# A change to a kernel

A Trainium2 kernel in raw Bass. Each change is traced through the code before it is run; then its result is given, and at the end why.

## The inputs

From the reference program:

~~~python
kernel_name = 'mk_seq_postln_d1_jaxref_r8_22b9d2'
_drawn_inputs = setup_inputs
def setup_inputs(seed: int=0):
    np.random.seed(seed)
    _w = jnp.asarray
    def _L0_attn_setup():
        import jax, jax.numpy as jnp
        import numpy as np
        B, S, E, H = (8, 128, 128, 16)
        EPS = 0.001
        key = jax.random.key(seed)
        ks = jax.random.split(key, 5)
        x = jax.random.normal(ks[0], (B, S, E), dtype=jnp.float32)
        Wq = jax.random.normal(ks[1], (E, E), dtype=jnp.float32) * 0.02
        Wk = jax.random.normal(ks[2], (E, E), dtype=jnp.float32) * 0.02
        Wv = jax.random.normal(ks[3], (E, E), dtype=jnp.float32) * 0.02
        rel_table = jax.random.normal(ks[4], (2 * S - 1, H), dtype=jnp.float32) * 0.02
        gamma = jnp.ones((E,), dtype=jnp.float32)
        beta = jnp.zeros((E,), dtype=jnp.float32)
        return {'x': x, 'Wq': Wq, 'Wk': Wk, 'Wv': Wv, 'rel_table': rel_table, 'gamma': gamma, 'beta': beta}
    _L0_attn_in = _L0_attn_setup()
    def _L0_ffn_setup():
        import jax, jax.numpy as jnp
        import numpy as np
        TOP_K = 4
        key = jax.random.key(seed)
        ks = jax.random.split(key, 5)
        B, T, D = (2, 128, 128)
        P, PD = (32, 32)
        return {'x': jax.random.normal(ks[0], (B, T, D), dtype=jnp.float32), 'hasher_w': jax.random.normal(ks[1], (PD, D), dtype=jnp.float32) * 0.03, 'keys': jax.random.normal(ks[2], (P, PD), dtype=jnp.float32) * 0.1, 'values_down': jax.random.normal(ks[3], (P, D, PD), dtype=jnp.float32) * 0.01, 'values_up': jax.random.normal(ks[4], (P, PD, D), dtype=jnp.float32) * 0.01, 'scale': jnp.full((1,), 0.1, dtype=jnp.float32)}
    _L0_ffn_in = _L0_ffn_setup()
    _d = {'L0_attn_x': _L0_attn_in['x'], 'L0_attn_Wq': _L0_attn_in['Wq'], 'L0_attn_Wk': _L0_attn_in['Wk'], 'L0_attn_Wv': _L0_attn_in['Wv'], 'L0_attn_rel_table': _L0_attn_in['rel_table'], 'L0_attn_gamma': _L0_attn_in['gamma'], 'L0_attn_beta': _L0_attn_in['beta'], 'L0_ffn_hasher_w': _L0_ffn_in['hasher_w'], 'L0_ffn_keys': _L0_ffn_in['keys'], 'L0_ffn_values_down': _L0_ffn_in['values_down'], 'L0_ffn_values_up': _L0_ffn_in['values_up'], 'L0_ffn_scale': _L0_ffn_in['scale']}
    _x0 = _d['L0_attn_x']
    _d['L0_attn_x'] = jax.random.normal(jax.random.fold_in(jax.random.key(seed), 1), (4, 512, 128), dtype=_x0.dtype)
    del _x0
    return _d
def setup_inputs(seed=0):
    import zlib
    import numpy as np
    out = dict(_drawn_inputs(seed))
    spreads = {'L0_attn_gamma': (1.0, 0.2), 'L0_attn_beta': (0.0, 0.1)}
    factors = {'L0_attn_Wq': 8.0,
     'L0_attn_Wk': 8.0,
     'L0_ffn_hasher_w': 42.005,
     'L0_ffn_keys': 41.407,
     'L0_ffn_values_down': 44.173,
     'L0_ffn_values_up': 40.714}
    for name, (base, spread) in spreads.items():
        noise = np.random.default_rng([zlib.crc32(name.encode()), seed]).standard_normal(out[name].shape)
        drawn = base * np.exp(spread * noise) if base else spread * noise
        out[name] = jnp.asarray(drawn.astype(out[name].dtype))
    for name, factor in factors.items():
        out[name] = (out[name] * factor).astype(out[name].dtype)
    return out
~~~

## The kernel

This version passes the check below. Parts that the changes do not touch are left out, as marked.

~~~python
import concourse.bass as bass
from concourse import mybir
from contextlib import ExitStack
def bass_postln_attention_product_key_ffn(nc, x, w_q, w_k, w_v, rel_table, gamma, beta,
                                          hasher_w, keys, values_down, values_up, ffn_scale, out):
    F32, BF16 = mybir.dt.float32, mybir.dt.bfloat16
    ALU, ACT, AX = mybir.AluOpType, mybir.ActivationFunctionType, mybir.AxisListType
    B, S, E = x.shape
    H = rel_table.shape[1]
    D = E // H
    P = 128
    C = S // P
    J = 4
    G = H // J
    U = G * C
    NE, PD = keys.shape
    NJ = P // PD
    FJ = NE // NJ
    PAIRS, HALF_TILE = G // 2, 16
    TOPK = 4
    PARTS = 3
# ... lines 22 to 24 left out
    LEAD = 7
    EARLY = (LEAD - 1) * C
    HPB = S // H
    LAST = rel_table.shape[0] - 1
    NWIN = S
    TILE = 32
    EPS_ATTENTION, EPS_LN = 1e-3, 1e-5
    FILLER, MARK = -3.0e38, 3.0e38
    def constant_from(h):
        return min(max(-(-(LAST - S + HPB + HPB * h) // HPB), 0), H)
    CG = sum(constant_from((g + 1) * J - 1) == 0 for g in range(G))
# ... lines 36 to 39 left out
    with ctx:
# ... lines 41 to 44 left out
        def sem(name):
            return ctx.enter_context(nc.semaphore(name))
        ident, ident_bf = sb("ident", [P, P]), sb("ident_bf", [P, P], BF16)
        minus_half = sb("minus_half", [P, C])
        wq_sb, wk_sb, wv_sb = sb("wq_sb", [P, E]), sb("wk_sb", [P, E]), sb("wv_sb", [P, E])
        gamma_sb, beta_sb = sb("gamma_sb", [P, E]), sb("beta_sb", [P, E])
        hasher_sb, keys_sb, keys_t = sb("hasher_sb", [PD, E]), sb("keys_sb", [NE, PD]), sb("keys_t", [PD, NE])
        sim_w = sb("sim_w", [P, NE])
# ... lines 53 to 55 left out
        rel_win = sb("rel_win", [P, NWIN // P, P])
        rel_t = sb("rel_t", [P, NWIN])
        x_sb = sb("x_sb", [P, B, C, E])
        parts = sb("parts", [P, B, 2, PARTS, S], BF16)
        resid = sb("resid", [P, 2, 2, S])
        v_all = sb("v_all", [P, C, H, B, D])
# ... lines 62 to 64 left out
        shift_parts = sb("shift_parts", [P, P // (J * C), J * C], BF16)
# ... lines 66 to 71 left out
        bias_t = sb("bias_t", [P, 2, S])
        bias_v = sb("bias_v", [P, C, H, B, D])
# ... lines 74 to 78 left out
        x1, x1_t = sb("x1", [P, 2, C, E]), sb("x1_t", [P, S])
        sim, top, taken = sb("sim", [P, C, NE + 8 - TOPK]), sb("top", [P, C, 8]), sb("taken", [P, C, 8])
        sdiff, sexp = sb("sdiff", [P, C, NE]), sb("sexp", [P, C, NE])
        marked, wexp = sb("marked", [P, C, NE + 8 - TOPK]), sb("wexp", [P, C, NE])
        wsum, winv = sb("wsum", [P, C]), sb("winv", [P, C])
        w_tok, w_res = sb("w_tok", [P, C, NE]), sb("w_res", [P, C, NE])
        w_parts, w_t = sb("w_parts", [P, C, PARTS, NE], BF16), sb("w_t", [PARTS * NE, S], BF16)
        spread = sb("spread", [PARTS * NE, FJ, NJ, PD], BF16)
        w_rows = sb("w_rows", [P, FJ, S])
        tanh_sb = sb("tanh_sb", [P, 3, S])
        hid = sb("hid", [P, FJ, S])
        y, y_out = sb("y", [P, C, E]), sb("y_out", [P, C, E])
        st_ps = pb("st_ps", [P, 3, S])
        sm_ps = pb("sm_ps", [P, 2, S])
        ov_ps = pb("ov_ps", [P, S])
        mi_ps = pb("mi_ps", [P, S])
        si_ps = pb("si_ps", [P, S])
        parts_dram = nc.dram_tensor("parts_dram", [B, 2, PARTS * D, H, S], BF16, kind="Internal").ap()
        rel_dram = nc.dram_tensor("rel_dram", [NWIN + P // H, H], F32, kind="Internal").ap()
# ... lines 98 to 104 stand in the diff
        high_made, resid_made, v_copied = sem("high_made"), sem("resid_made"), sem("v_copied")
        first_mid, first_split, mid_made, low_made = sem("first_mid"), sem("first_split"), sem("mid_made"), sem("low_made")
        last_copied, last_resid = sem("last_copied"), sem("last_resid")
        first_written = sem("first_written")
        parts_written = [sem(f"parts_written{b}") for b in range(B)]
        stack_loaded = [sem(f"stack_loaded{g}") for g in range(G)]
        shift_loaded = [sem(f"shift_loaded{g}") for g in range(G)]
        table_mm, table_copied = sem("table_mm"), sem("table_copied")
        bias_mm, bias_copied, bias_turned, bias_kept = (
            sem("bias_mm"), sem("bias_copied"), sem("bias_turned"), sem("bias_kept"))
        scores_ready, probs_ready, pv_done = sem("scores_ready"), sem("probs_ready"), sem("pv_done")
        sm_ready, max_ready = sem("sm_ready"), sem("max_ready")
        shift_chain, shift_split = sem("shift_chain"), sem("shift_split")
        v_ready, o_copied, rsum_ready = sem("v_ready"), sem("o_copied"), sem("rsum_ready")
        xb_ready = sem("xb_ready")
        misc_ready, misc_done, hidden_made = sem("misc_ready"), sem("misc_done"), sem("hidden_made")
        side_ready, side_done = sem("side_ready"), sem("side_done")
        dve_step, pool_step, act_step = sem("dve_step"), sem("pool_step"), sem("act_step")
        spread_made, w_split, w_chain = sem("spread_made"), sem("w_split"), sem("w_chain")
        tail_spread, tail_copied = sem("tail_spread"), sem("tail_copied")
        tail_made, late_step, late_pool = sem("tail_made"), sem("late_step"), sem("late_pool")
        tail_down, tail_normed = sem("tail_down"), sem("tail_normed")
        tail_up, tail_y, half_made = sem("tail_up"), sem("tail_y"), sem("half_made")
        weighed, tail_weighed = sem("weighed"), sem("tail_weighed")
        y_made, y_stored = sem("y_made"), sem("y_stored")
# ... lines 130 to 160 left out
        def here(n, attention, experts, more, late):
            if n in SPREAD and not attention:
                return False
            return (late if n[:2] == "up" else attention if n in OWN else experts) and (more or n != "shift0")
        def jobs_at(kind, u):
            table = {SECOND: SECOND_JOBS, LAST_ONE: LAST_JOBS, TAIL: TAIL_JOBS}.get(kind, JOBS)
            return table.get(u, ([], []))
# ... lines 168 to 203 left out
        POOL_STEPS = ["bias", "aeps", "acentre", "apow", "ascale", "gamma", "resid", "beps", "bcentre", "bpow",
# ... lines 205 to 217 left out
        ACT_TAIL = ["tanh0", "sexp"] + [f"tanh{j}" for j in TAIL_DOWN[1:]]
        def act_at(f, name):
            return f * len(ACT_STEPS) + ((ACT_TAIL if f == B - 1 else ACT_STEPS).index(name) + 1)
        def turned_bank(b):
            return [st_ps[:, 0, :], ov_ps[:, :], sm_ps[:, 0, :], sm_ps[:, 1, :]][b]
        def qk_bank(b, a):
            return [(st_ps[:, 1, :], st_ps[:, 2, :]), (mi_ps[:, :], si_ps[:, :])][b % 2][a]
        def v_bank(b):
            return [st_ps[:, 0, :], ov_ps[:, :]][b % 2]
# ... lines 227 to 233 stand in the diff
            return t == 0
        def apart(engine):
            engine.sem_inc(waits_met, 1)
        def rounds(engine, round_):
            for t, kind in enumerate(KINDS[:-1]):
                round_(t, *kind)
        def half_of(rows, half):
            return rows[half * (S // 2):(half + 1) * (S // 2)].rearrange("(c p) e -> p c e", p=P)
        block = ctx.enter_context(nc.Block())
        @block.sync
        def _(sp):
            def load_slice(t, g):
                if not is0(t):
                    sp.wait_ge(scores_ready, (t - 1) * (J * U) + J * C * (g + 1))
                    apart(sp)
                for a, stack in enumerate((q_stack, k_stack)):
                    rows = [[H * S, PARTS * D], [0, PARTS]] if a == 0 else [[0, PARTS], [H * S, PARTS * D]]
                    src = bass.AP(parts_dram.tensor, (t * 2 + a) * PARTS * D * H * S + g * J * S, rows + [[1, J * S]])
                    sp.dma_start(stack[0:TERMS, g * J:(g + 1) * J, :], src).then_inc(stack_loaded[g], 16)
            def load_shift(t, g):
                sp.wait_ge(misc_done, shift_job(t, g, is_kept))
                sp.dma_start(q_stack[SHIFT_ROW:SHIFT_ROW + PARTS, g * J:(g + 1) * J, :]
                             .rearrange("i h (c q) -> i (h c) q", c=C), shift_rows[:, :]).then_inc(shift_loaded[g], 16)
# ... lines 257 to 269 stand in the diff
                         bass.AP(rel_table.tensor, LAST * H, [[0, NWIN + P // H - LAST - 1], [1, H]])).then_inc(rel_written, 16)
            def load_tables():
                sp.wait_ge(rel_written, 32)
                sp.dma_start(rel_win[:], bass.AP(rel_dram.tensor, 0, [[H, P], [H * P, NWIN // P], [1, P]])) \
                  .then_inc(rel_loaded, 16)
                sp.dma_start(hasher_sb[:], hasher_w).then_inc(keys_loaded, 16)
# ... lines 276 to 283 stand in the diff
                        else:
                            sp.wait_ge(*((high_made, a + 1), (first_mid, a + 1), (first_split, a + 1))[i])
                        rows = parts_dram[b, a, :, heads].rearrange("(i d) h s -> i h d s" if a == 0 else
# ... lines 287 to 292 stand in the diff
            load_slice(0, 0)
            write_parts(0, slice(J, H), parts_written[0])
            sp.wait_ge(parts_written[0], 2 * PARTS * 16)
            for g in range(1, G):
                load_slice(0, g)
            load_shift(0, 0)
            sp.dma_start(gamma_sb[:], bass.AP(gamma.tensor, 0, [[0, P], [1, E]])).then_inc(rows_loaded, 16)
            sp.dma_start(scale_sb[:], bass.AP(ffn_scale.tensor, 0, [[0, P], [1, 1]])).then_inc(rows_loaded, 16)
            write_parts(1, slice(0, H), parts_written[1])
            sp.dma_start(down_sb[:], values_down.rearrange("n d p -> d n p")).then_inc(experts_loaded, 16)
            sp.dma_start(up_sb[:], values_up.rearrange("(j n) p d -> (n p) j d", j=FJ)).then_inc(experts_loaded, 16)
            def round_(t, attention, experts, more, late):
                if attention:
                    if not is0(t):
                        load_slice(t, G - 1)
                    load_shift(t, 1)
                    for b in [1] if t == 0 else range(2, B) if t == 1 else []:
                        sp.wait_ge(parts_written[b], 2 * PARTS * 16)
# ... lines 311 to 313 left out
                    if is0(t):
                        write_parts(2, slice(0, H), parts_written[2])
# ... lines 316 to 327 left out
            def store(f):
                sp.wait_ge(y_made, f + 1)
                apart(sp)
                sp.dma_start(out[f].rearrange("(c p) e -> p c e", p=P), y_out[:]).then_inc(y_stored, 16)
            rounds(sp, round_)
            store(B - 2)
            sp.wait_ge(y_made, B)
            apart(sp)
            sp.dma_start(half_of(out[B - 1], 0), y_out[:, 0:C // 2]).then_inc(y_stored, 16)
            sp.wait_ge(y_stored, 16 * (B + 1) + 1)
        @block.gpsimd
        def _(pool):
            def split_shift(t, g):
                n, m = t * G + g, neg_max[:, g % 2, :]
                pool.wait_ge(max_ready, n * (J * C) + J * C)
                if not (is0(t) and g == 0):
                    pool.wait_ge(misc_ready, shift_job(t, g - 1, is_misc) if g else shift_job(t - 1, G - 1, is_misc))
                    apart(pool)
                nc.gpsimd.tensor_copy(shift_parts[:, 0, :], m).then_inc(shift_chain, 1)
                pool.wait_ge(shift_chain, n * 3 + 1)
                nc.gpsimd.tensor_sub(shift_res[:], m, shift_parts[:, 0, :]).then_inc(shift_chain, 1)
                pool.wait_ge(shift_chain, n * 3 + 2)
                apart(pool)
                nc.gpsimd.tensor_copy(shift_parts[:, 1, :], shift_res[:]).then_inc(shift_chain, 1)
                pool.wait_ge(shift_chain, n * 3 + 3)
                nc.gpsimd.tensor_sub(shift_parts[:, 2, :], shift_res[:], shift_parts[:, 1, :]).then_inc(shift_split, 1)
            def fetch_values(t, g):
# ... lines 355 to 358 left out
                nc.gpsimd.tensor_copy(v_cur[:, :, g * J:(g + 1) * J, first:first + D],
                                      v_all[:, :, g * J:(g + 1) * J, t, :]).then_inc(v_ready, 1)
# ... lines 361 to 393 left out
            def low_parts(b):
                for a in range(2):
                    pool.wait_ge(mid_made, split_count(b, a))
                    nc.gpsimd.tensor_sub(parts[:, b, a, 2, :], resid[:, b % 2, a], parts[:, b, a, 1, :]) \
                        .then_inc(low_made, 1)
            nc.gpsimd.memset(ident[:], 0.0).then_inc(consts_made, 1)
            pool.wait_ge(consts_made, 1)
            nc.gpsimd.affine_select(out=ident[:], in_=ident[:], compare_op=ALU.not_equal, fill=1.0, base=0,
                                    pattern=[[-1, P]], channel_multiplier=1).then_inc(consts_made, 1)
            two_ones = 1.0019378662109375
            pool.wait_ge(consts_made, 2)
            nc.gpsimd.memset(k_stack[64:P].bitcast(F32), two_ones).then_inc(stack_set, 1)
            pool.wait_ge(stack_set, 1)
            nc.gpsimd.memset(v_cur[:], 0.0).then_inc(consts_made, 1)
            nc.gpsimd.memset(minus_half[:], -0.5).then_inc(consts_made, 1)
            nc.gpsimd.memset(sim[:, :, NE:], FILLER)
            nc.gpsimd.memset(taken[:, :, TOPK:], FILLER).then_inc(consts_made, 1)
            nc.gpsimd.memset(shift_parts[:], 0.0).then_inc(consts_made, 1)
            pool.wait_ge(consts_made, 6)
            nc.gpsimd.tensor_copy(ident_bf[:], ident[:]).then_inc(consts_made, 1)
# ... lines 414 to 418 left out
            i.then_inc(consts_made, 1)
# ... lines 420 to 423 left out
            pool.wait_ge(beta_loaded, 16)
# ... lines 425 to 428 left out
            pool.wait_ge(v_copied, B)
            for g in range(G):
                fetch_values(0, g)
            for a in range(2):
                pool.wait_ge(last_copied, a + 1)
                nc.gpsimd.tensor_sub(resid[:, 1, a], resid[:, 1, a], parts[:, B - 1, a, 0, :]).then_inc(last_resid, 1)
# ... lines 435 to 438 left out
            for i in range(PARTS):
                rows = slice(i * NE, (i + 1) * NE)
                pool.wait_ge(consts_made, 8)
                if i:
                    pool.wait_ge(spread_made, i)
                nc.gpsimd.tensor_copy(spread[rows], ident[rows, rows].rearrange("r (j n) -> r j n", j=FJ).unsqueeze(3)
                                      .to_broadcast([NE, FJ, NJ, PD])).then_inc(spread_made, 1)
# ... lines 446 to 499 left out
            nc.gpsimd.tensor_tensor(sdiff[:], sim[:, :, 0:NE], top[:, :, 0:1].to_broadcast([P, C, NE]),
# ... lines 501 to 512 left out
        def _(act):
            def copy(dst, src, scale=1.0):
                return nc.scalar.activation(dst, src, ACT.Copy, scale=scale)
            def middle_parts(b):
                for a in range(2):
                    act.wait_ge(*((last_resid, a + 1) if b == B - 1 else (resid_made, 2 * b + a + 1)))
                    copy(parts[:, b, a, 1, :], resid[:, b % 2, a]).then_inc(mid_made if b else first_mid, 1)
            def x_copy(b):
                act.wait_ge(x_turned, b + 1)
                copy(x_t(b), turned_bank(b)).then_inc(xt_copied, 1)
            def high_parts(b):
# ... lines 524 to 529 stand in the diff
            middle_parts(0)
            x_copy(2)
            x_copy(3)
# ... lines 533 to 550 stand in the diff
                    act.wait_ge(bias_turned, g - CG - 1)
                n = constant_from((g + 1) * J - 1) + 1
                turned = bias_t[:, g % 2, :].rearrange("p (a r) -> p r a", r=H)
                made = bias_banks(g)[0][:, 0:n * HPB].rearrange("p (r a) -> p r a", r=n)
                copy(turned[:, 0:n, :], made)
                copy(turned[:, n:, :], made[:, n - 1:n, :].to_broadcast([P, H - n, HPB])).then_inc(bias_copied, 1)
            def bias_keep(g):
                act.wait_ge(bias_turned, g - CG + 1)
                copy(bias_v[:, :, g * J:(g + 1) * J].rearrange("p c j b d -> p c (j b d)"),
                     bias_banks(g)[1].rearrange("p (c n) -> p c n", c=C)).then_inc(bias_kept, 1)
            def bias_spread():
                act.wait_ge(bias_mm, 1)
                n = CG * J * B * D
                copy(bias_v[:, :, 0:CG * J].rearrange("p c h b d -> p c (h b d)"),
                     st_ps[:, 2, 0:n].unsqueeze(1).to_broadcast([P, C, n])).then_inc(bias_kept, 1)
            def shift_copy(t, g):
                act.wait_ge(misc_ready, shift_job(t, g, is_misc))
                if not (is0(t) and g == 0):
                    act.wait_ge(shift_loaded[(g - 1) % G], 16 * (t if g == 0 else t + 1))
# ... lines 570 to 582 stand in the diff
                n = t * U + u
                act.wait_ge(scores_ready, J * n + j + 1)
                if j == 0 and not (is0(t) and u < 2):
                    act.wait_ge(pv_done, n - 1)
                nc.scalar.activation(probs[:, u % 2, j, :], st_ps[:, score_bank(u * J + j), :], ACT.Exp,
                                     scale=SCORE_SCALE).then_inc(probs_ready, 1)
            def o_copy(t, n, in_round):
                act.wait_ge(pv_done, t * U + 2 * C * (n + 1))
                if not (is0(t) and n == 0):
                    name = f"o{(n - 1) % PAIRS}"
                    act.wait_ge(*((side_ready, job(in_round, name, is_side)) if is_side(name) else
                                  (misc_ready, job(in_round, name, is_misc))))
                copy(o_sb[:], ov_ps[:]).then_inc(o_copied, 1)
            def expert_copy(t, name):
                f = t - 1
                if name == "x1t":
                    act.wait_ge(misc_ready, job(t, name, is_misc))
                    copy(x1_t[:], mi_ps[:]).then_inc(misc_done, 1)
                    return
                if name == "sim":
                    act.wait_ge(misc_ready, job(t, name, is_misc))
                    copy(sim[:, :, 0:NE], mi_ps[:, 0:C * NE].rearrange("p (c n) -> p c n", c=C)).then_inc(misc_done, 1)
                    return
                if name == "wt":
                    act.wait_ge(side_ready, job(t, name, is_side))
                    copy(w_t[:], si_bf[0:PARTS * NE, 0:S]).then_inc(side_done, 1)
                elif name in SPREAD:
# ... lines 610 to 613 left out
                    copy(w_rows[:, j], si_ps[:]).then_inc(side_done, 1)
                else:
                    act.wait_ge(misc_ready, job(t, name, is_misc))
                    j = int(name[4:])
                    nc.scalar.activation(tanh_sb[:, j % 3, :], mi_ps[:], ACT.Tanh, scale=0.5).then_inc(act_step, 1)
            def round_(t, attention, experts, more, late):
                def copies(half):
                    for name in half:
                        if name.startswith("shift") and here(name, attention, experts, more, late):
                            shift_copy(*((t, int(name[5:])) if name != "shift0" else (t + 1, 0)))
                        elif name in ("x1t", "sim", "wt") + SPREAD or name.startswith("down"):
                            if here(name, attention, experts, more, late):
                                expert_copy(t, name)
                for u in range(U):
                    before, behind = jobs_at((attention, experts, more, late), u)
# ... lines 629 to 634 stand in the diff
                        o_copy(t, 0, t)
                    copies(before)
                    if u == 8 and experts:
                        act.wait_ge(pool_step, pool_at(t - 1, "sdiff"))
                        nc.scalar.activation(sexp[:], sdiff[:], ACT.Exp).then_inc(act_step, 1)
                    if attention:
                        exp(t, u, J - 1)
                    copies(behind)
            rounds(act, round_)
# ... lines 644 to 648 left out
            copy(o_sb[:], ov_ps[:]).then_inc(o_copied, 1)
# ... lines 650 to 662 left out
            for n, j in enumerate(TAIL_POOL):
                act.wait_ge(tail_spread, j + 1)
                copy(w_rows[:, j], tail_bank(j)).then_inc(tail_copied, 1)
# ... lines 666 to 669 left out
        def _(dve):
            nc.vector.memset(q_stack[64:P].bitcast(F32), 0.0).then_inc(rows_cleared, 1)
            def resids(b):
                for a in range(2):
                    dve.wait_ge(high_made, 2 * b + a + 1)
                    nc.vector.tensor_sub(resid[:, b % 2, a], qk_bank(b, a), parts[:, b, a, 0, :]).then_inc(resid_made, 1)
            def v_copy(b):
                dve.wait_ge(v_made, b + 1)
                nc.vector.tensor_copy(v_all[:, :, :, b, :].rearrange("p c h d -> p (c h) d"),
                                      v_bank(b).rearrange("p (n d) -> p n d", d=D)).then_inc(v_copied, 1)
            resids(0)
            for a in range(2):
                dve.wait_ge(first_mid, a + 1)
                nc.vector.tensor_sub(parts[:, 0, a, 2, :], resid[:, 0, a], parts[:, 0, a, 1, :]).then_inc(first_split, 1)
# ... lines 684 to 689 left out
            def maximum(t, pos, c):
                n, g = t * U + pos, (pos // J) % G
                dve.wait_ge(sm_ready, C * n + c + 1)
                if pos % J == 0 and c == 0 and not (is0(t) and pos // J < 2):
                    dve.wait_ge(shift_split, t * G + pos // J - 1)
# ... lines 695 to 699 left out
            def attend(t, n, in_round):
# ... lines 701 to 703 left out
                else:
                    dve.wait_ge(misc_ready, job(in_round, name, is_misc))
# ... lines 706 to 715 left out
            def add_bias(f, part):
                heads = slice(part.start // D, part.stop // D)
                dve.wait_ge(side_done if part.start == 0 else misc_done,
                            job(f, "o0", is_side) if part.start == 0 else job(f + 1, f"o{PAIRS - 1}", is_kept))
                nc.vector.tensor_tensor(z[:, :, part].rearrange("p c (h d) -> p c h d", d=D),
                                        attn[:, :, part].rearrange("p c (h d) -> p c h d", d=D),
                                        bias_v[:, :, heads, f, :], ALU.add).then_inc(tail_made, 1)
# ... lines 723 to 773 left out
            def expert_steps(t, u, s, place):
# ... lines 775 to 785 left out
                elif at == place["stats_b"]:
                    dve.wait_ge(pool_step, pool_at(f, "resid"))
# ... lines 788 to 806 left out
            def late_y(f, in_round):
                dve.wait_ge(side_ready, job(in_round, f"up{FJ - 1}", is_side))
                nc.vector.scalar_tensor_tensor(out=flat(y), in0=x1[:, f % 2].rearrange("p c e -> p (c e)"), scalar=2.0, in1=si_ps[:],
                                               op0=ALU.mult, op1=ALU.add).then_inc(side_done, 1)
            def late_stats_of(f, in_round, chunks=range(C)):
                dve.wait_ge(side_done, job(in_round, f"up{FJ - 1}", is_side))
# ... lines 813 to 918 left out
        def _(pe):
            mi_bf, si_bf = mi_ps[:, :].bitcast(BF16), si_ps[:, :].bitcast(BF16)
            pitch = rel_t[:, :].ap[0][0]
# ... lines 922 to 926 left out
            def make_qk(b, a):
                pe.wait_ge(xt_copied, b + 1)
                if b >= 2:
                    pe.wait_ge(high_made, 2 * (b - 2) + a + 1)
                    pe.wait_ge(resid_made, 2 * (b - 2) + a + 1)
                nc.tensor.matmul(qk_bank(b, a), (wq_sb, wk_sb)[a][:], x_t(b), start=True, stop=True).then_inc(qk_made, 1)
            def make_v(b):
                pe.wait_ge(xt_copied, b + 1)
                if b >= 2:
                    pe.wait_ge(v_copied, b - 1)
# ... lines 937 to 940 left out
            def tiled(dst, weights, moving, **flags):
                for n in range(weights.shape[-1] // TILE):
                    i = nc.tensor.matmul(dst[n * TILE:(n + 1) * TILE], weights[:, n * TILE:(n + 1) * TILE], moving,
                                         **flags)
                return i
            def tiled_turn(dst, src, idn):
                for n in range(src.shape[-1] // TILE):
                    i = nc.tensor.transpose(dst[n * TILE:(n + 1) * TILE], src[:, n * TILE:(n + 1) * TILE], idn)
                return i
            def whole(dst, weights, moving, **flags):
                return nc.tensor.matmul(dst, weights, moving, **flags)
            def maximum_scores(t, pos, c, product=tiled):
                n, h = t * U + pos, pos % U
                k = C * n + c
                if pos % J == 0 and c == 0:
                    pe.wait_ge(stack_loaded[pos // J % G], 32 * (t + pos // U) + 32)
                if not (is0(t) and pos == 0 and c < 2):
                    pe.wait_ge(max_ready, k - 1)
                product(sm_ps[:, c % 2, :], q_stack[0:SHIFT_ROW, h, c * P:(c + 1) * P], k_stack[0:SHIFT_ROW, h, :],
                        start=True, stop=True).then_inc(sm_ready, 1)
            def scores(t, u, j):
                n, g, kc, k = t * U + u, u // C, u % C, u * J + j
                if j == 0 and kc == 0:
                    pe.wait_ge(shift_loaded[g], 16 * t + 16)
                if not (is0(t) and k < 3):
                    pe.wait_ge(probs_ready, J * n + j + 1 - scores_since(k))
                tiled(st_ps[:, score_bank(k), :], k_stack[:, g * J + j, kc * P:(kc + 1) * P],
                      q_stack[:, g * J + j, :], start=True, stop=True).then_inc(scores_ready, 1)
# ... lines 969 to 974 stand in the diff
                last = n == B * U - 1
                if not last:
                    pe.wait_ge(probs_ready, J * n + J)
                for j in range(J):
                    if last:
                        pe.wait_ge(probs_ready, J * n + j + 1)
                    i = nc.tensor.matmul(ov_ps[j * TILE:(j + 1) * TILE, :], v_cur[:, kc, g * J + j, :],
                                         probs[:, u % 2, j, :], start=(g % 2 == 0 and kc == 0),
                                         stop=(g % 2 == 1 and kc == C - 1))
                i.then_inc(pv_done, 1)
            def turn(dst, src, idn):
                return nc.tensor.transpose(dst, src, idn)
            def up(f, j, in_round):
                if j == 0:
                    count = job(in_round, f"up{FJ - 1}", is_side) - 1
# ... lines 990 to 992 left out
                for c in range(C):
                    i = tiled(si_ps[:, c * P:(c + 1) * P], hid[:, j, c * P:(c + 1) * P], up_sb[:, j, :],
# ... lines 995 to 1009 left out
            def misc(t, name, kind):
# ... lines 1011 to 1031 left out
                elif name.startswith("shift"):
                    g = int(name[5:])
                    pe.wait_ge(shift_split, (t + 1 if g == 0 else t) * G + g + 1)
                    i = tiled_turn(mi_bf[:, 0:P], shift_parts[:].rearrange("p i n -> p (i n)"), ident_bf[:])
                elif name == "x1t":
                    if t < B:
                        pe.wait_ge(pool_step, pool_at(f, "bscale"))
                    for c in range(C):
                        if t == B:
                            pe.wait_ge(tail_normed, c + 1)
                        i = turn(bank[:, c * P:(c + 1) * P], x1[:, f % 2, c, :], ident[:])
                elif name == "sim":
                    pe.wait_ge(misc_done, job(t, "x1t", is_kept))
                    for c in range(C):
                        i = tiled(bank[:, c * NE:(c + 1) * NE], x1_t[:, c * P:(c + 1) * P], sim_w[:],
                                  start=True, stop=True)
                elif name == "wt":
                    pe.wait_ge(w_split, f + 1)
                    pe.wait_ge(spread_made, PARTS)
                    for c in range(C):
                        i = tiled_turn(si_bf[0:PARTS * NE, c * P:(c + 1) * P],
                                       w_parts[:, c].rearrange("p i n -> p (i n)"), ident_bf[:])
                elif name in SPREAD:
                    pe.wait_ge(side_done, job(t, "wt", is_side))
                    i = spread_weights(bank[:, :], int(name[1:]))
                else:
                    j = int(name[4:])
                    if j == 0:
                        pe.wait_ge(experts_loaded, 32)
                    i = tiled(mi_ps[:], down_sb[:, j * NJ:(j + 1) * NJ, :].rearrange("k n d -> k (n d)"), x1_t[:],
                              start=True, stop=True)
                i.then_inc(ready, 1)
# ... lines 1064 to 1081 stand in the diff
            make_v(1)
# ... lines 1083 to 1148 stand in the diff
                    for name in half:
                        if here(name, *kind):
                            misc(t, name, kind)
                for u in range(U):
                    before, behind = jobs_at(kind, u)
                    todo = maxima_of(t, u, more) if attention else []
                    def maxima(k):
                        for pos_c in todo[k:k + 1] if k < C - 1 else todo[k:]:
                            maximum_scores(t, *pos_c)
                    def score(*heads):
# ... lines 1159 to 1168 stand in the diff
                    elif u == 0 and experts:
                        values(t - 1, U - 1)
                    maxima(2)
                    jobs(before)
                    score(3)
                    maxima(3)
                    jobs(behind)
            rounds(pe, round_)
            def keep_running(bank, n):
                for _ in range(n):
                    nc.tensor.matmul(bank, ident_bf[:], k_stack[:, 0, :], start=True, stop=True)
            def tail_spreading(j):
                spread_weights(tail_bank(j), j, product=whole).then_inc(tail_spread, 1)
# ... lines 1182 to 1188 left out
            for c in range(C):
                i = turn(mi_ps[:, c * P:(c + 1) * P], o_sb[:, c * P:(c + 1) * P], ident[:])
            i.then_inc(misc_ready, 1)
            for j in range(FJ):
                up(f - 1, j, B)
            keep_running(st_ps[:, 0, :], 8)
# ... lines 1195 to 1246 left out
        args.append(nc.dram_tensor(name, a.shape, _mybir.dt.from_np(a.dtype), kind="ExternalInput").ap())
# ... lines 1248 to 1251 left out
~~~

## The check

Each version is built for the chip and then run in the instruction-level simulator with its race detector on. The run must end, and the outputs must be finite and agree with the reference within bounds. A version can fail by a data race, a semaphore race, a deadlock, NaN or inf, wrong values, a read of memory that it has not written, or a refusal by the build. The simulator fills memory that was never written with NaN and refuses most reads of bytes that still belong to an earlier tile. The race detector takes semaphore waits and drains, with what follows from them, as order. Queue order serves between TensorE's matmuls and transposes, except in the row-tile case below; on another engine it does not order a compute instruction's write after an earlier compute instruction's read, whatever the distance. It also counts as data races, when nothing orders them, two engines on one PSUM bank and 32-partition quadrant, reads included; two matmuls from different row tiles of one tiling mode into one bank and quadrant; and two Pool instructions in which different Q7 cores both read or both write the same 16 partitions, the cores being counted from each operand's start partition. A wait on an engine's compute instruction covers its earlier compute instructions. Most reads of SBUF or PSUM bytes last written under another tensor's name are refused, padding included.

## Change 1, to the kernel above

~~~diff
--- before.py
+++ after.py
@@ -98,7 +98,8 @@
         waits_met = sem("waits_met")
         consts_made, stack_set, rows_cleared = sem("consts_made"), sem("stack_set"), sem("rows_cleared")
         x_loaded = [sem(f"x_loaded{b}") for b in range(B)]
-        proj_loaded, rows_loaded, beta_loaded = sem("proj_loaded"), sem("rows_loaded"), sem("beta_loaded")
+        rows_loaded, beta_loaded = sem("rows_loaded"), sem("beta_loaded")
+        proj_loaded = [sem(f"proj_loaded{n}") for n in "qkv"]
         rel_written, rel_loaded = sem("rel_written"), sem("rel_loaded")
         keys_loaded, experts_loaded = sem("keys_loaded"), sem("experts_loaded")
         x_turned, xt_copied, qk_made, v_made = sem("x_turned"), sem("xt_copied"), sem("qk_made"), sem("v_made")
@@ -227,7 +228,7 @@
         def x_t(b):
             return hid[:, b, :]
         def bias_banks(g):
-            return [(st_ps[:, 0, :], st_ps[:, 2, :]), (st_ps[:, 1, :], st_ps[:, 0, :])][(g - CG) % 2]
+            return st_ps[:, g - CG, :], ov_ps[:, :]
         def split_count(b, a):
             return 2 * (b - 1) + a + 1
         def is0(t):
@@ -257,13 +258,8 @@
             sp.sem_inc(y_stored, 1)
             def load_x(b):
                 sp.dma_start(x_sb[:, b], x[b].rearrange("(c p) e -> p c e", p=P)).then_inc(x_loaded[b], 16)
-            load_x(0)
-            sp.dma_start(wq_sb[:], w_q).then_inc(proj_loaded, 16)
-            load_x(1)
-            sp.dma_start(wk_sb[:], w_k).then_inc(proj_loaded, 16)
-            load_x(2)
-            load_x(3)
-            sp.dma_start(wv_sb[:], w_v).then_inc(proj_loaded, 16)
+            for b in range(B):
+                load_x(b)
             sp.dma_start(beta_sb[:], bass.AP(beta.tensor, 0, [[0, P], [1, E]])).then_inc(beta_loaded, 16)
             sp.dma_start(rel_dram[0:LAST + 1, :], rel_table).then_inc(rel_written, 16)
             sp.dma_start(rel_dram[LAST + 1:, :],
@@ -276,8 +272,6 @@
                 sp.dma_start(keys_sb[:], keys).then_inc(keys_loaded, 16)
             def write_parts(b, heads, written):
                 for i in range(PARTS):
-                    if b == 0 and heads.start == 0 and i == 1:
-                        load_tables()
                     for a in range(2):
                         if b:
                             sp.wait_ge(low_made, split_count(b, a))
@@ -287,6 +281,7 @@
                                                                    "(d i) h s -> i h d s", i=PARTS)
                         sp.dma_start(rows[i], parts[heads.start * D:heads.stop * D, b, a, i]).then_inc(written, 16)
             write_parts(0, slice(0, J), first_written)
+            load_tables()
             sp.wait_ge(first_written, 2 * PARTS * 16)
             sp.wait_ge(stack_set, 1)
             sp.wait_ge(rows_cleared, 1)
@@ -524,6 +519,8 @@
                 for a in range(2):
                     act.wait_ge(qk_made, 2 * b + a + 1)
                     copy(parts[:, b, a, 0, :], qk_bank(b, a)).then_inc(high_made, 1)
+            for dst, src, loaded in ((wq_sb, w_q, proj_loaded[0]), (wk_sb, w_k, proj_loaded[1]), (wv_sb, w_v, proj_loaded[2])):
+                nc.scalar.dma_start(dst[:], src).then_inc(loaded, 16)
             x_copy(0)
             x_copy(1)
             high_parts(0)
@@ -533,18 +530,13 @@
             high_parts(1)
             middle_parts(1)
             high_parts(2)
+            act.wait_ge(table_mm, 1)
+            copy(rel_t[:], mi_ps[:, :]).then_inc(table_copied, 1)
+            act.wait_ge(table_mm, 2)
+            copy(keys_t[:], si_ps[0:PD, 0:NE]).then_inc(table_copied, 1)
             middle_parts(2)
-            act.wait_ge(table_mm, 1)
-            copy(rel_t[:], st_ps[:, 0, :]).then_inc(table_copied, 1)
-            act.wait_ge(table_mm, 2)
-            copy(keys_t[:], st_ps[0:PD, 1, 0:NE]).then_inc(table_copied, 1)
             act.wait_ge(table_mm, 3)
-            copy(sim_w[:], st_ps[:, 2, 0:NE]).then_inc(table_copied, 1)
-            high_parts(B - 1)
-            for a in range(2):
-                act.wait_ge(low_made, split_count(1, a))
-                copy(resid[:, 1, a], qk_bank(B - 1, a)).then_inc(last_copied, 1)
-            middle_parts(B - 1)
+            copy(sim_w[:], si_ps[:, 0:NE]).then_inc(table_copied, 1)
             def bias_copy(g):
                 act.wait_ge(bias_mm, g - CG + 2)
                 if g >= CG + 2:
@@ -570,13 +562,16 @@
                 copy(shift_rows[:, :], mi_bf[0:PARTS * J * C, 0:P]).then_inc(misc_done, 1)
             mi_bf, si_bf = mi_ps[:, :].bitcast(BF16), si_ps[:, :].bitcast(BF16)
             bias_spread()
-            for g in range(CG, G):
+            high_parts(B - 1)
+            for a in range(2):
+                act.wait_ge(low_made, split_count(1, a))
+                copy(resid[:, 1, a], qk_bank(B - 1, a)).then_inc(last_copied, 1)
+            bias_copy(CG)
+            shift_copy(0, 0)
+            for g in range(CG + 1, G):
                 bias_copy(g)
-                if g == CG:
-                    shift_copy(0, 0)
-                if g > CG:
-                    bias_keep(g - 1)
-            bias_keep(G - 1)
+                bias_keep(g - 1)
+            middle_parts(B - 1)
             act.wait_ge(rows_loaded, 32)
             copy(half_scale[:], scale_sb[:], 0.5).then_inc(table_copied, 1)
             def exp(t, u, j):
@@ -629,6 +624,8 @@
                     if attention:
                         for j in range(J - 1):
                             exp(t, u, j)
+                    if u == 0 and is0(t):
+                        bias_keep(G - 1)
                     if u == 0 and experts:
                         o_copy(t - 1, PAIRS - 1, t - 1)
                     if u == 2 * C and attention:
@@ -969,6 +966,8 @@
             def values(t, u):
                 n, g, kc = t * U + u, u // C, u % C
                 if kc == 0:
+                    if is0(t) and g == 0:
+                        pe.wait_ge(bias_kept, G - CG + 1)
                     pe.wait_ge(v_ready, t * G + g + 1)
                     if g % 2 == 0 and not (is0(t) and g == 0):
                         pe.wait_ge(o_copied, t * PAIRS + g // 2)
@@ -1064,18 +1063,36 @@
             def spread_weights(bank, j, product=tiled):
                 return product(bank, spread[:, j].rearrange("r n p -> r (n p)"), w_t[:], start=True, stop=True)
             early = [divmod(k, C) for k in range(EARLY)]
-            def early_maxima(n, most=J * C + 2):
+            def early_maxima(n, most=J * C + 2, product=whole):
                 for _ in range(n):
                     if early and EARLY - len(early) < most:
-                        maximum_scores(0, *early.pop(0), product=whole)
+                        maximum_scores(0, *early.pop(0), product=product)
+            def bias_turn(g):
+                pe.wait_ge(bias_copied, g - CG + 1)
+                pe.wait_ge(v_copied, B) if g == CG else pe.wait_ge(bias_kept, g - CG + 1)
+                for c in range(C):
+                    i = turn(bias_banks(g)[1][:, c * P:(c + 1) * P], bias_t[:, g % 2, c * P:(c + 1) * P], ident[:])
+                i.then_inc(bias_turned, 1)
+            def bias_product(g, kc):
+                n = constant_from((g + 1) * J - 1) + 1
+                for j in range(J):
+                    h = g * J + j
+                    window = bass.AP(rel_t, S - 1 - HPB * h + (P // H) * kc, [[pitch, P], [HPB, n], [-1, HPB]])
+                    i = nc.tensor.matmul(bias_banks(g)[0][j * TILE:(j + 1) * TILE, 0:n * HPB],
+                                         v_all[:, kc, h].rearrange("p b d -> p (b d)"), window,
+                                         start=(kc == 0), stop=(kc == C - 1))
+                if kc == C - 1:
+                    i.then_inc(bias_mm, 1)
             pe.wait_ge(consts_made, 2)
             turn_x(0)
             turn_x(1)
-            pe.wait_ge(proj_loaded, 48)
+            pe.wait_ge(proj_loaded[0], 16)
             make_qk(0, 0)
+            pe.wait_ge(proj_loaded[1], 16)
             make_qk(0, 1)
             turn_x(2)
             turn_x(3)
+            pe.wait_ge(proj_loaded[2], 16)
             make_v(0)
             make_qk(1, 0)
             make_qk(1, 1)
@@ -1083,66 +1100,50 @@
             make_qk(2, 0)
             make_qk(2, 1)
             make_v(2)
+            pe.wait_ge(high_made, 4)
+            pe.wait_ge(resid_made, 4)
+            pe.wait_ge(rel_loaded, 16)
+            for n in range(NWIN // P):
+                i = turn(mi_ps[:, n * P:(n + 1) * P], rel_win[:, n, :], ident[:])
+            i.then_inc(table_mm, 1)
             make_v(3)
+            pe.wait_ge(keys_loaded, 32)
+            turn(si_ps[0:PD, 0:NE], keys_sb[:], ident[0:NE, 0:NE]).then_inc(table_mm, 1)
             pe.wait_ge(xt_copied, B)
             early_maxima(2)
-            pe.wait_ge(rel_loaded, 16)
-            pe.wait_ge(v_copied, 3)
-            for n in range(NWIN // P):
-                i = turn(st_ps[:, 0, n * P:(n + 1) * P], rel_win[:, n, :], ident[:])
-            i.then_inc(table_mm, 1)
-            pe.wait_ge(keys_loaded, 32)
+            pe.wait_ge(table_copied, 2)
+            nc.tensor.matmul(si_ps[:, 0:NE], hasher_sb[:], keys_t[:], start=True, stop=True).then_inc(table_mm, 1)
+            early_maxima(2)
+            pe.wait_ge(v_copied, B)
             pe.wait_ge(high_made, 6)
             pe.wait_ge(resid_made, 6)
-            early_maxima(1)
-            turn(st_ps[0:PD, 1, 0:NE], keys_sb[:], ident[0:NE, 0:NE]).then_inc(table_mm, 1)
-            early_maxima(1)
-            pe.wait_ge(table_copied, 2)
-            nc.tensor.matmul(st_ps[:, 2, 0:NE], hasher_sb[:], keys_t[:], start=True, stop=True).then_inc(table_mm, 1)
-            make_qk(B - 1, 0)
-            early_maxima(1)
-            make_qk(B - 1, 1)
-            early_maxima(1)
-            pe.wait_ge(table_copied, 3)
-            pe.wait_ge(v_copied, B)
             for kc in range(C):
                 i = nc.tensor.matmul(st_ps[:, 2, 0:CG * J * B * D], rel_t[:, LAST:LAST + P],
                                      v_all[:, kc, 0:CG * J].rearrange("p h b d -> p (h b d)"),
                                      start=(kc == 0), stop=(kc == C - 1))
                 early_maxima(1 + kc % 2)
             i.then_inc(bias_mm, 1)
-            def bias_turn(g):
-                pe.wait_ge(bias_copied, g - CG + 1)
-                pe.wait_ge(bias_kept, g - CG + 1) if g == CG else pe.wait_ge(bias_copied, 2)
-                for c in range(C):
-                    i = turn(bias_banks(g)[1][:, c * P:(c + 1) * P], bias_t[:, g % 2, c * P:(c + 1) * P], ident[:])
-                i.then_inc(bias_turned, 1)
-            for g in range(CG, G):
-                if g >= CG + 2:
-                    pe.wait_ge(bias_copied, g - CG - 1)
-                n = constant_from((g + 1) * J - 1) + 1
-                for kc in range(C):
-                    for j in range(J):
-                        h = g * J + j
-                        window = bass.AP(rel_t, S - 1 - HPB * h + (P // H) * kc, [[pitch, P], [HPB, n], [-1, HPB]])
-                        i = nc.tensor.matmul(bias_banks(g)[0][j * TILE:(j + 1) * TILE, 0:n * HPB],
-                                             v_all[:, kc, h].rearrange("p b d -> p (b d)"), window, start=(kc == 0), stop=(kc == C - 1))
-                    if kc == C - 1:
-                        i.then_inc(bias_mm, 1)
-                    early_maxima(1, J * C + 2 if g == CG else EARLY)
-                if g == CG:
-                    early_maxima(EARLY)
-                    pe.wait_ge(last_copied, 2)
-                    pe.wait_ge(consts_made, 8)
-                    pe.wait_ge(shift_split, 1)
-                    turn(mi_bf[:, 0:P], shift_parts[:].rearrange("p i n -> p (i n)"), ident_bf[:]) \
-                        .then_inc(misc_ready, 1)
-                if g > CG:
-                    bias_turn(g - 1)
-                    early_maxima(2, EARLY)
-            bias_turn(G - 1)
-            early_maxima(EARLY, EARLY)
-            pe.wait_ge(bias_kept, G - CG + 1)
+            make_qk(B - 1, 0)
+            early_maxima(1)
+            pe.wait_ge(table_copied, 3)
+            make_qk(B - 1, 1)
+            early_maxima(1)
+            for kc in range(C):
+                bias_product(CG, kc)
+                early_maxima(2, J * C + 2, tiled)
+            early_maxima(EARLY, product=tiled)
+            bias_product(G - 1, 0)
+            bias_product(G - 1, 1)
+            pe.wait_ge(last_copied, 2)
+            pe.wait_ge(consts_made, 8)
+            pe.wait_ge(shift_split, 1)
+            turn(mi_bf[:, 0:P], shift_parts[:].rearrange("p i n -> p (i n)"), ident_bf[:]).then_inc(misc_ready, 1)
+            early_maxima(2, EARLY, tiled)
+            bias_product(G - 1, 2)
+            bias_product(G - 1, 3)
+            early_maxima(2, EARLY, tiled)
+            bias_turn(CG)
+            early_maxima(EARLY, EARLY, tiled)
             def round_(t, attention, experts, more, late):
                 kind = (attention, experts, more, late)
                 def jobs(half):
@@ -1159,10 +1160,15 @@
                         for j in heads:
                             if attention:
                                 scores(t, u, j)
-                    spread = not any(here(n, *kind) and n[:2] in ("do", "up") for n in jobs_at(kind, u - 1)[1])
+                    spread = not any(here(n, *kind) and n[:2] in ("do", "up") for n in jobs_at(kind, u - 1)[1]) \
+                        and not (is0(t) and u == 0)
                     score(*range(1 + spread))
                     maxima(0)
+                    if is0(t) and u == 0:
+                        pe.wait_ge(bias_copied, G - CG)
                     score(*range(1 + spread, 3))
+                    if is0(t) and u == 0:
+                        bias_turn(G - 1)
                     maxima(1)
                     if u and attention:
                         values(t, u - 1)
~~~

### Trace

1. The diff, hunk by hunk.
 - `proj_loaded` becomes three semaphores.
 - `bias_banks(g)` becomes `st_ps[:, g - CG]` and `ov_ps`.
 - SP loads the four x blocks back to back; the wq, wk and wv loads move to the ACT queue. `load_tables()` moves after the first `write_parts`.
 - ACT: `rel_t` comes from `mi_ps`, `keys_t` and `sim_w` from `si_ps`; `middle_parts(2)`, `high_parts(3)`, the `resid` copies and `middle_parts(3)` move later. `bias_keep(G-1)` moves into round 0, after three exps.
 - PE: `values` gains a `bias_kept` wait; the preamble is reordered, with some early maxima tiled; `bias_turn(G-1)` moves into round 0 behind a `bias_copied` wait.

2. Constants. B=4, S=512, C=4, J=4, G=4, U=16, EARLY=24. `rel_table` has 255 rows, so LAST=254, and HPB=32. `constant_from(h)` is h-7 clamped at 0: heads 3 and 7 give 0, 11 gives 4, 15 gives 8. So CG=2, and g=2,3 use `st_ps` banks 0 and 1, with n=5 and 9 (160 and 288 columns, inside a bank).

3. Projection loads. `nc.scalar.dma_start` is a plain copy into SBUF, allowed from ACT. Each has its own semaphore; PE waits 16 on index 0 before `make_qk(0, 0)`, index 1 before `make_qk(0, 1)`, index 2 before `make_v(0)`. Later uses follow in PE order. Closed.

4. Does moving `load_tables` block SP? `write_parts(0, slice(0, J))` needs `high_made`, `first_mid`, `first_split`, all from block 0. PE needs `rel_loaded` only after `make_v(2)`, so no ring forms. `rel_written` reaches 32 from two DMAs and the wait is 32.

5. Table banks. Is `mi_ps` free when the `rel_win` transposes write it? Its last users are `qk_bank(1, 0)` readers: ACT `high_parts(1)` and DVE `resids(1)`. PE waits `high_made` 4 and `resid_made` 4, which covers `si_ps` too. `keys_t` is copied at `table_mm` 2; the hasher product waits `table_copied` 2; `sim_w` is copied at `table_mm` 3. `make_qk(3, 0)` overwrites `mi_ps` after `table_copied` 2, and `make_qk(3, 1)` overwrites `si_ps` after `table_copied` 3. All four accesses are ordered.

6. Is there a ring through ACT's table copies? ACT waits `table_mm` 1 and 2 before `middle_parts(2)`. PE reaches those transposes after `make_v(2)`, `resid_made` 4 and, for the keys, `make_v(3)`; none of these needs `middle_parts(2)`. The DVE order of `resids(1)` and `v_copy` is left out; by purpose `resids(1)` needs only `high_made` 4, given before the table copies.

7. Early maxima. Counts: 2, 2 (4 in all), then 1+2+1+2 over kc (10), 1, 1 (12), then 2 per trip until the cap of 18. Sixteen are enough for `split_shift(0, 0)`, which waits `max_ready` 16. Later 2, 2 and the rest give 24. k=2 waits `max_ready` 1, k=23 waits 22. Positions 4 and 5 need `stack_loaded[1]`, which SP fills before `load_shift(0, 0)`. Tiled and whole products into one `sm_ps` bank are separated by `max_ready`; both take the same contraction rows, so there is no row-tile clash.

8. Bias banks. The spread product writes bank 2 after `high_made` 6, `resid_made` 6 and `v_copied` 4, covering readers of banks 0, 1 and 2. `bias_product(2)` writes bank 0, previously `v_bank(2)`, covered by `v_copied`. `bias_product(3)` writes bank 1, previously `qk_bank(2, 0)`, covered. Could the shift transpose or the maxima between its kc trips clear the open group? They go to `mi_ps` and `sm_ps`. The Trainium skill's PSUM page says a first matmul clears its own bank and the quadrants written; each j has its own quadrant.

9. Increments of `bias_mm`: 1 spread, 2 for g=2, 3 for g=3. `bias_copy` waits 2 and 3. `bias_turn(2)` waits `bias_copied` 1 and `v_copied` 4 (v_bank(3) was `ov_ps`). `bias_keep(2)` waits `bias_turned` 1 and gives `bias_kept` 2. `bias_turn(3)` waits `bias_copied` 2 and `bias_kept` 2, so the shared `ov_ps` is read before being rewritten. `bias_keep(3)` waits `bias_turned` 2 and gives 3 = G-CG+1, exactly what `values(0, 0)` awaits before its first write to `ov_ps`.

10. First scores. In round 0, u=0, `spread` is now False, so only head 0 goes first. If `score_bank` counts 0, 1, 2 (its lines are left out), head 0 takes bank 0, whose reader `bias_copy(2)` is covered by the `bias_copied` 1 wait. Heads 1 and 2 follow `bias_copied` 2; bank 2's reader `bias_spread` is earlier on ACT than that copy, and a wait on a compute instruction covers that engine's earlier compute instructions. The rearrangement of `spread` fits this mapping.

11. Does round 0 lock? ACT runs exp 0, 1, 2 and then waits `bias_turned` 2. PE issues scores 0 to 2 with no probability wait (k<3), then `bias_turn(3)`, which needs only ACT work before the round. The fourth exp and `values` come later on both sides. No ring.

12. `middle_parts(3)` now follows `shift_copy(0, 0)` on ACT. Can Pool be waiting on it before `split_shift(0, 0)`? The chain would be Pool `low_parts(3)` waiting `mid_made`, ACT waiting `misc_ready`, PE waiting `shift_split` 1. Pool's order after the `last_resid` loop is left out. `write_parts(3)` is a matter of the rounds, after `load_shift(0, 0)`, so nothing printed forces `low_parts(3)` first; the question stays open without a fault shown. `last_copied` itself needs `low_made` 2 from block 1 only, and ACT gives `mid_made` for it early.

13. Readers of `bias_v`. Pool's addition of `bias_v` for f=0 waits on an output-turn job; that follows `o_copy`, which follows `bias_keep(3)` on ACT and `values` on PE, so the late keep is ordered before it.

14. Weighing. Every new PSUM reuse has a matching count, and the semaphore totals agree. The riskiest new access is `bias_turn(3)` and then `values(0, 0)` in `ov_ps` inside the round; `bias_kept` 2 and `pe.wait_ge(bias_kept, G - CG + 1)` close it. The remaining doubt is a deadlock through Pool's unprinted order. The forecast is a pass.

Verdict before the run: it passes the check (chance of passing: 80 in 100).

### Result

The version passed the check.

## Why change 1 passed

A near version failed with a data race:

~~~text
PsumBankConflict: PSUM bank conflict (core 0): Activation READ(st_ps) and the earlier PE WRITE(st_ps) both use PSUM bank 1, partitions 0-31, and nothing orders them: the earlier instruction is PE instruction #110 and engine Activation is only synchronized with PE instructions through #104.
Prior Instruction I-2738 :  PE Matmult wait:S[bias_kept]>=1 out=[dt.float32@st_ps_set+512:[[1536, 32], [1, 288]]] in=[dt.float32@rel_t_set+127:[[512, 128], [32, 9], [-1, 32]], dt.float32@v_all_set+384:[[2048, 128], [1, 32]]] start_tensor_calc=True stop_tensor_calc=False tile_size=(128, 32) tile_position=(0, 0) 
[cut]
~~~

From that version to this one (the hunks that bear on the fault; 2 others are left out):

~~~diff
--- before.py
+++ after.py
@@ -1131,24 +1131,18 @@
             for kc in range(C):
                 bias_product(CG, kc)
-                early_maxima(2, J * C + 2)
-            early_maxima(EARLY)
-            bias_product(CG + 1, 0)
-            bias_product(CG + 1, 1)
+                early_maxima(2, J * C + 2, tiled)
+            early_maxima(EARLY, product=tiled)
+            bias_product(G - 1, 0)
+            bias_product(G - 1, 1)
             pe.wait_ge(last_copied, 2)
             pe.wait_ge(consts_made, 8)
             pe.wait_ge(shift_split, 1)
             turn(mi_bf[:, 0:P], shift_parts[:].rearrange("p i n -> p (i n)"), ident_bf[:]).then_inc(misc_ready, 1)
-            early_maxima(2, EARLY)
-            bias_product(CG + 1, 2)
-            early_maxima(1, EARLY)
-            bias_product(CG + 1, 3)
-            early_maxima(1, EARLY)
+            early_maxima(2, EARLY, tiled)
+            bias_product(G - 1, 2)
+            bias_product(G - 1, 3)
+            early_maxima(2, EARLY, tiled)
             bias_turn(CG)
-            pe.wait_ge(bias_kept, 1)
-            for kc in range(C):
-                bias_product(G - 1, kc)
-                early_maxima(1, EARLY)
-            bias_turn(G - 2)
-            early_maxima(EARLY, EARLY)
+            early_maxima(EARLY, EARLY, tiled)
             def round_(t, attention, experts, more, late):
                 kind = (attention, experts, more, late)
~~~

The riskiest place is `st_ps` bank 1. ACT's `bias_copy(3)` reads it after `act.wait_ge(bias_mm, g - CG + 2)`, which is 3: one increment from the spread product, one each from groups 2 and 3. That count orders the read only if no later product writes the bank before a wait on the copy. Here each group is produced once, and PE's wait on the copy in round 0, `pe.wait_ge(bias_copied, G - CG)`, precedes head 1's scores.

The near version produced group 3 twice: `bias_product(CG + 1, 0)` to `bias_product(CG + 1, 3)`, then, since G-1 = CG+1 = 3, the loop `bias_product(G - 1, kc)` behind `pe.wait_ge(bias_kept, 1)`. I-2738 is the first product of that second pass: it carries that wait, starts at `st_ps_set+512` (bank 1), covers 288 = 9*32 columns, and its window offset is 127 = 511 - 32*12, so head 12, kc = 0. The third `bias_mm` increment released ACT after the first pass, so the reader, likely `bias_copy(3)`, was ordered only through PE #104, while the write is #110.

The rule, that two engines on one bank and quadrant must be ordered, is in the message and the PSUM page. Dropping the second pass removes the unordered write.

On a chip. No chip run of this version is shown, and a pass in the simulator leaves that open.

The trace in hindsight. The forecast was right. Steps 8 and 9 decided it: step 8 closed the earlier readers of banks 0 to 2, and step 9 counted `bias_mm` as 1, 2, 3, with one product per group, which is what the near version broke. Step 11's check that round 0 cannot lock also held. Steps 6, 10 and 12 rest on left-out lines: DVE's order by purpose, `score_bank`, and Pool's order with the time of `write_parts(3)`. The pass settles the deadlock doubt of step 12 for the simulator, and shows no race in step 10's bank use; it does not show the left-out mapping itself.

To carry over. When a preamble is reordered and a product loop is split into single calls, list which group each call names with the constants put in, and check that, after the increment that releases a bank's reader, no call writes that bank again before a wait on the reader.
